# A change to a kernel

A Trainium2 kernel in raw Bass. Each change is traced through the code before it is run; then its result is given, and at the end why.

## The inputs

From the reference program:

~~~python
kernel_name = 'mk_xattn_ffn_d1_seqx_r8_e0f634'
~~~

The reference program's inputs, by name, type and shape:

~~~text
x: float32 [128, 64, 128]
ctx_1024: float32 [128, 64, 128]
mask_BxS2_bf0: bool [128, 64]
L0_xattn_Wq: float32 [128, 1024]
L0_xattn_Wk: float32 [128, 1024]
L0_xattn_Wv: float32 [128, 1024]
L0_xattn_Wo: float32 [1024, 128]
L0_xattn_bo: float32 [128]
L0_ffn_w_gate: float32 [512, 128]
L0_ffn_w_up: float32 [512, 128]
L0_ffn_w_down: float32 [128, 512]
~~~

## The kernel

This version passes the check below.

~~~python
import math
from contextlib import ExitStack
import numpy as np
import concourse.bass as bass
from concourse import mybir
F32 = mybir.dt.float32
F32R = mybir.dt.float32r
BF16 = mybir.dt.bfloat16
U8 = mybir.dt.uint8
ALU = mybir.AluOpType
ACT = mybir.ActivationFunctionType
AX = mybir.AxisListType.X
P = 128
FLT_MAX = float(np.finfo(np.float32).max)
ROUND = 1.5 * 2.0**23
EPS_LN = 1e-5
EPS_Q = 1e-5
QMAX = 127.0
def build(nc, x, ctx, mask, wq, wk, wv, wo, bo, w_gate, w_up, w_down, ident, causal, chooser, out):
    B, S, D = x.shape
    INNER = wq.shape[1]
    DH = 64
    H = INNER // DH
    HP = H // 2
    F = w_gate.shape[0]
    FB = F // P
    PAIRS = B * S // P
    GP = 4
    GROUPS = PAIRS // GP
    BODY = 2 * GP
    BODIES = PAIRS // BODY
    BANK = 512
    SCALE = DH ** -0.5
    assert D == P and 2 * S == P and H == 16 and PAIRS % BODY == 0 and F == BANK
    tok = lambda a: a.rearrange("b s d -> (b s) d").rearrange("(g q p) d -> g p q d", q=GP, p=P)
    x_g, ctx_g, out_g = tok(x), tok(ctx), tok(out)
    with ExitStack() as es:
        sb = lambda name, shape, dt=F32: es.enter_context(nc.sbuf_tensor(name, shape, dt))
        sem = lambda name: es.enter_context(nc.semaphore(name))
        ps = lambda name, n: es.enter_context(nc.psum_tensor(name, [P, n * BANK], F32))
        ps_s = ps("ps_s", 2)
        ps_kv = ps("ps_kv", 2)
        ps_a = ps("ps_a", 1)
        ps_b = ps("ps_b", 1)
        ps_g = ps("ps_g", 1)
        ps_u = ps("ps_u", 1)
        id_sb = sb("id_sb", [P, P])
        causal_sb = sb("causal_sb", [P, S])
        bo_sb = sb("bo_sb", [P, D])
        m_hi = sb("m_hi", [P, 2, HP, D], F32R)
        m_lo = sb("m_lo", [P, 2, HP, D], F32R)
        n_sb = sb("n_sb", [P, 2, HP, D])
        wg_t = sb("wg_t", [P, F], BF16)
        wu_t = sb("wu_t", [P, F], BF16)
        wd_t = sb("wd_t", [P, FB, D], BF16)
        ws = sb("ws", [P, 3])
        ws_rec = sb("ws_rec", [P, 3])
        ws_half = sb("ws_half", [P, 1])
        neg_half = sb("neg_half", [P, 1])
        neg_round = sb("neg_round", [P, 1])
        bias_sb = sb("bias_sb", [P, PAIRS, S])
        ctx_in = [sb(f"ctx_in{i}", [P, GP, D]) for i in range(2)]
        x_in = [sb(f"x_in{i}", [P, GP, D]) for i in range(2)]
        x_res = [sb(f"x_res{i}", [P, GP, D]) for i in range(2)]
        xn = [sb(f"xn{i}", [P, GP, D]) for i in range(2)]
        ctx_t = [sb(f"ctx_t{i}", [P, GP * P]) for i in range(2)]
        xn_t = [sb(f"xn_t{i}", [P, GP * P]) for i in range(2)]
        ct_hi = sb("ct_hi", [P, GP * P], F32R)
        ct_lo = sb("ct_lo", [P, GP * P], F32R)
        kp = [sb(f"kp{i}", [P, H, GP * P]) for i in range(2)]
        x1 = [sb(f"x1_{i}", [P, GP, D]) for i in range(2)]
        vp = [sb(f"vp{i}", [P, 2, HP, D]) for i in range(2)]
        prob = [sb(f"prob{i}", [P, H, S]) for i in range(2)]
        prob_t = sb("prob_t", [P, HP, P])
        row_max = [sb(f"row_max{i}", [P, H]) for i in range(2)]
        row_sum = sb("row_sum", [P, H])
        row_rec = [sb(f"row_rec{i}", [P, H]) for i in range(2)]
        st1, mv1, ve1, rs1 = sb("st1", [P, 6]), sb("mv1", [P, 2]), sb("ve1", [P, 1]), sb("rs1", [P, 1])
        st2, mv2, ve2, rs2 = sb("st2", [P, 6]), sb("mv2", [P, 2]), sb("ve2", [P, 1]), sb("rs2", [P, 1])
        xn2 = sb("xn2", [P, D])
        xq = sb("xq", [P, D])
        xq_t = sb("xq_t", [P, P], BF16)
        amax2, clip2, qs2 = sb("amax2", [P, 1]), sb("clip2", [P, 1]), sb("qs2", [P, 1])
        g_half = sb("g_half", [P, 4])
        h_scale = sb("h_scale", [P, 4])
        o_scale = sb("o_scale", [P, 4])
        tanh_sb = sb("tanh_sb", [P, F])
        gated = sb("gated", [P, F])
        hid = sb("hid", [P, F])
        hid_q = sb("hid_q", [P, F])
        hid_t = sb("hid_t", [P, FB, P], BF16)
        amax3, clip3, rec3, qs3 = (sb(n, [P, 1]) for n in ("amax3", "clip3", "rec3", "qs3"))
        scratch = kp[1][:, :, :].rearrange("p a b -> p (a b)")
        cut = lambda i, n=1024: scratch[:, i * 1024:i * 1024 + n]
        w_raw = [cut(0), cut(1), cut(2)]
        w_t = [cut(3 + i).rearrange("p (a d) -> p a d", d=D) for i in range(3)]
        wo_sb = cut(6).rearrange("p (a d) -> p a d", d=D)
        f_raw = kp[0][:, :, :].rearrange("p a b -> p (a b)")[:, 0:3 * F].rearrange("p (w f) -> p w f", w=3)
        tern = [hid, hid_q, gated]
        ones_sb = xn2
        f_sum = row_sum
        mask_u8 = sb("mask_u8", [2, PAIRS * S], U8)
        mask_bf = sb("mask_bf", [2, PAIRS * S], BF16)
        choose_f = sb("choose_f", [2, P])
        choose = sb("choose", [2, P], BF16)
        wqkv_in, wo_in, ffn_in, id_in, mask_in, small_in = (sem(n) for n in (
            "wqkv_in", "wo_in", "ffn_in", "id_in", "mask_in", "small_in"))
        ctx_loaded = [sem(f"ctx_loaded{i}") for i in range(2)]
        x_loaded = [sem(f"x_loaded{i}") for i in range(2)]
        xres_loaded = [sem(f"xres_loaded{i}") for i in range(2)]
        stored = [sem(f"stored{i}") for i in range(2)]
        const_set, absum_done, mean_ready, mean_done, tern_step = (sem(n) for n in (
            "const_set", "absum_done", "mean_ready", "mean_done", "tern_step"))
        wt_ready, wt_act, wt_dve, tern_t, tern_evac = (sem(n) for n in (
            "wt_ready", "wt_act", "wt_dve", "tern_t", "tern_evac"))
        m_ready, m_hi_done, m_lo_done, n_ready, n_done = (sem(n) for n in (
            "m_ready", "m_hi_done", "m_lo_done", "n_ready", "n_done"))
        mask_step, maskrow_ready, bias_done = sem("mask_step"), sem("maskrow_ready"), sem("bias_done")
        ctxt_ready, xnt_ready, k_ready, v_ready, scores_ready = (sem(n) for n in (
            "ctxt_ready", "xnt_ready", "k_ready", "v_ready", "scores_ready"))
        pt_ready, attn_ready, xqt_ready, gate_ready, up_ready, ht_ready, down_ready = (sem(n) for n in (
            "pt_ready", "attn_ready", "xqt_ready", "gate_ready", "up_ready", "ht_ready", "down_ready"))
        ctxt_evac, xnt_evac, k_evac, v_evac, pt_evac, xqt_evac, ht_evac, exp_done, tanh_done = (sem(n) for n in (
            "ctxt_evac", "xnt_evac", "k_evac", "v_evac", "pt_evac", "xqt_evac", "ht_evac", "exp_done", "tanh_done"))
        ctlo_ready, biased, max_done, sum_step, ln1_step, xn_ready = (sem(n) for n in (
            "ctlo_ready", "biased", "max_done", "sum_step", "ln1_step", "xn_ready"))
        x1_done, ln2_step, xq_ready, h_step, hq_ready, x2_done = (sem(n) for n in (
            "x1_done", "ln2_step", "xq_ready", "h_step", "hq_ready", "x2_done"))
        shifted, normed, rstd1_done, rstd2_done, xres_ready = (sem(n) for n in (
            "shifted", "normed", "rstd1_done", "rstd2_done", "xres_ready"))
        LN1_STEPS, LN2_STEPS, H_STEPS = 3, 9, 7
        def live(it, c, back=0):
            return not isinstance(it, int) or 0 <= BODY * it + c - back < PAIRS
        def group_ahead(it, c, n):
            return not isinstance(it, int) or 2 * it + c // GP + n < GROUPS
        def slots(eng, slot, tail):
            for c in range(BODY):
                slot(0, c)
            with eng.Fori(1, BODIES - 1) as it:
                for c in range(BODY):
                    slot(it, c)
            for c in range(BODY + tail):
                slot(BODIES - 1, c)
        block = es.enter_context(nc.Block())
        @block.sync
        def _(sp):
            sp.dma_start(id_sb[:], ident).then_inc(id_in, 16)
            for w, dst in zip((wq, wk, wv), w_raw):
                sp.dma_start(dst, w).then_inc(wqkv_in, 16)
            for w, t in enumerate((w_gate, w_up)):
                sp.dma_start(f_raw[:, w, :].rearrange("p (a d) -> p a d", d=D),
                             t.rearrange("(a p) d -> p a d", p=P)).then_inc(ffn_in, 16)
            sp.dma_start(f_raw[:, 2, :], w_down).then_inc(ffn_in, 16)
            sp.dma_start(wo_sb, wo.rearrange("(a p) e -> p a e", p=P)).then_inc(wo_in, 16)
            for g in range(2):
                sp.dma_start(x_in[g][:], x_g[g]).then_inc(x_loaded[g], 16)
                sp.dma_start(ctx_in[g][:], ctx_g[g]).then_inc(ctx_loaded[g], 16)
            sp.dma_start(mask_u8[:, :].rearrange("b (p j) -> b p j", j=S),
                         mask.rearrange("(p b) j -> b p j", b=2)).then_inc(mask_in, 16)
            sp.dma_start(causal_sb[:], causal).then_inc(small_in, 16)
            sp.dma_start(choose_f[:], chooser).then_inc(small_in, 16)
            sp.dma_start(bo_sb[:], bo.rearrange("(o d) -> o d", o=1).broadcast_to([P, D])).then_inc(small_in, 16)
            sp.dma_start(x_res[0][:], x_g[0]).then_inc(xres_loaded[0], 16)
            def group(it, par):
                g = 2 * it + par
                dyn = lambda v, k: v[g + k] if isinstance(it, int) else v[bass.ds(g + k, 1)].rearrange(
                    "o p q d -> (o p) q d")
                if group_ahead(it, par * GP, 2):
                    sp.wait_ge(xn_ready, GP * g + GP)
                    sp.dma_start(x_in[par][:], dyn(x_g, 2)).then_inc(x_loaded[par], 16)
                    sp.wait_ge(ctxt_ready, g + 1)
                    sp.dma_start(ctx_in[par][:], dyn(ctx_g, 2)).then_inc(ctx_loaded[par], 16)
                if group_ahead(it, par * GP, 1):
                    if not isinstance(it, int) or g:
                        sp.wait_ge(x1_done, GP * g)
                    sp.dma_start(x_res[1 - par][:], dyn(x_g, 1)).then_inc(xres_loaded[1 - par], 16)
                if not isinstance(it, int) or g:
                    sp.wait_ge(x2_done, GP * g)
                    sp.dma_start(dyn(out_g, -1), x1[1 - par][:]).then_inc(stored[1 - par], 16)
            for par in range(2):
                group(0, par)
            with sp.Fori(1, BODIES - 1) as it:
                for par in range(2):
                    group(it, par)
            for par in range(2):
                group(BODIES - 1, par)
            sp.wait_ge(x2_done, PAIRS)
            sp.dma_start(out_g[GROUPS - 1], x1[1][:]).then_inc(stored[1], 16)
            for i in range(2):
                sp.wait_ge(stored[i], 16 * BODIES)
        @block.tensor
        def _(pe):
            mm = nc.tensor.matmul
            banks = [ps_s[:, 0:BANK], ps_s[:, BANK:], ps_kv[:, 0:BANK], ps_kv[:, BANK:],
                     ps_a[:, :], ps_b[:, :], ps_g[:, :], ps_u[:, :]]
            pe.wait_ge(id_in, 16)
            pe.wait_ge(wqkv_in, 48)
            for w in range(3):
                for half in range(2):
                    for k in range(4):
                        a = 4 * half + k
                        t = nc.tensor.transpose(banks[2 * w + half][:, k * P:(k + 1) * P],
                                                w_raw[w][:, a * P:(a + 1) * P], id_sb[:])
                    t.then_inc(wt_ready, 1)
            pe.wait_ge(absum_done, 3)
            pe.wait_ge(const_set, 3)
            mm(ps_g[:, 0:3], ones_sb[:], f_sum[:, 0:3], start=True, stop=True).then_inc(mean_ready, 1)
            for w in range(3):
                pe.wait_ge(tern_step, 3 * w + 3)
                if w == 0:
                    pe.wait_ge(mean_done, 1)
                if w == 2:
                    pe.wait_ge(tern_evac, 1)
                dst = (ps_g, ps_u, ps_g)[w]
                for k in range(4):
                    t = nc.tensor.transpose(dst[:, k * P:(k + 1) * P], tern[w][:, k * P:(k + 1) * P], id_sb[:])
                t.then_inc(tern_t, 1)
            pe.wait_ge(wt_act, 3)
            pe.wait_ge(wt_dve, 3)
            for par in range(2):
                r = slice(DH * par, DH * par + DH)
                for half in range(2):
                    for k in range(4):
                        a = 4 * half + k
                        t = mm(banks[2 * par + half][:, k * P:(k + 1) * P], w_t[1][r, a, :], w_t[0][r, a, :],
                               start=True, stop=True)
                    t.then_inc(m_ready, 1)
            pe.wait_ge(wo_in, 16)
            pe.wait_ge(tern_evac, 3)
            for par in range(2):
                r = slice(DH * par, DH * par + DH)
                for half in range(2):
                    for k in range(4):
                        a = 4 * half + k
                        t = mm(banks[4 + 2 * par + half][:, k * P:(k + 1) * P], w_t[2][r, a, :], wo_sb[r, a, :],
                               start=True, stop=True)
                    t.then_inc(n_ready, 1)
            pe.wait_ge(mask_step, 2)
            for k in range(8):
                if k < 4:
                    pe.wait_ge(m_lo_done, k + 1)
                else:
                    pe.wait_ge(n_done, k - 3)
                mm(banks[k], choose[:], mask_bf[:, k * BANK:(k + 1) * BANK],
                   start=True, stop=True).then_inc(maskrow_ready, 1)
            def transpose_group(par):
                for src, dst, done in ((ctx_in, ps_b, ctxt_ready), (xn, ps_a, xnt_ready)):
                    for k in range(GP):
                        t = nc.tensor.transpose(dst[:, k * P:(k + 1) * P], src[par][:, k, :], id_sb[:])
                    t.then_inc(done, 1)
            def k_unit(h, bank):
                dst = ps_kv[:, bank * BANK:(bank + 1) * BANK]
                hi, lo = m_hi[:, h % 2, h // 2, :], m_lo[:, h % 2, h // 2, :]
                mm(dst, hi, ct_hi[:], start=True, stop=False)
                mm(dst, hi, ct_lo[:], start=False, stop=False)
                mm(dst, lo, ct_hi[:], start=False, stop=True).then_inc(k_ready, 1)
            pe.wait_ge(bias_done, 8)
            pe.wait_ge(ctx_loaded[0], 16)
            pe.wait_ge(xn_ready, GP)
            transpose_group(0)
            pe.wait_ge(ctxt_evac, 2)
            pe.wait_ge(ctlo_ready, 1)
            for h in range(H):
                if h >= 2:
                    pe.wait_ge(k_evac, h - 1)
                k_unit(h, h % 2)
            pe.wait_ge(ctx_loaded[1], 16)
            pe.wait_ge(xn_ready, 2 * GP)
            pe.wait_ge(xnt_evac, 1)
            transpose_group(1)
            def slot(it, c):
                s = BODY * it + c
                g, q, par = 2 * it + c // GP, c % GP, c // GP % 2
                def v_unit(u):
                    b, half = u // 2, u % 2
                    if live(it, c, 1) or u:
                        pe.wait_ge(v_evac, 4 * s + u)
                    for h2 in range(2):
                        t = mm(ps_kv[h2 * S:(h2 + 1) * S, 0:BANK],
                               ctx_t[par][:, q * P + b * S:q * P + b * S + S],
                               n_sb[:, h2, 4 * half:4 * half + 4, :].rearrange("p a e -> p (a e)"),
                               start=True, stop=True)
                    t.then_inc(v_ready, 1)
                def v_and_k(units):
                    for u in units:
                        if live(it, c):
                            v_unit(u)
                            if group_ahead(it, c, 1):
                                if q == 0 and u == 0:
                                    pe.wait_ge(ctlo_ready, g + 2)
                                pe.wait_ge(k_evac, 16 + 4 * s + u)
                                k_unit(4 * q + u, 1)
                if live(it, c):
                    if q == 0:
                        pe.wait_ge(k_evac, 16 * g + 16)
                        pe.wait_ge(xnt_evac, g + 1)
                    if live(it, c, 1):
                        pe.wait_ge(biased, s)
                    for half in range(2):
                        for b in range(2):
                            cols = slice(q * P + b * S, q * P + b * S + S)
                            t = mm(ps_s[b * S:(b + 1) * S, half * BANK:(half + 1) * BANK], xn_t[par][:, cols],
                                   kp[par][:, half * 8:half * 8 + 8, cols], start=True, stop=True)
                    t.then_inc(scores_ready, 1)
                if live(it, c, 2):
                    if live(it, c, 3):
                        pe.wait_ge(h_step, H_STEPS * (s - 3) + 2)
                    pe.wait_ge(xq_ready, s - 1)
                    nc.tensor.transpose(ps_u[:, 0:P], xq[:], id_sb[:]).then_inc(xqt_ready, 1)
                if live(it, c) and q == 0 and group_ahead(it, c, 1):
                    pe.wait_ge(ctxt_evac, 2 * g + 4)
                    pe.wait_ge(xnt_evac, g + 2)
                if live(it, c, 3):
                    pe.wait_ge(hq_ready, s - 2)
                    for k in range(FB):
                        t = nc.tensor.transpose(ps_b[:, k * P:(k + 1) * P], hid_q[:, k * P:(k + 1) * P], id_sb[:])
                    t.then_inc(ht_ready, 1)
                def prob_transposes(half, dst):
                    for k in range(4):
                        a = 4 * half + k
                        t = nc.tensor.transpose(
                            dst[:, k * P:(k + 1) * P],
                            prob[(c - 1) % 2][:, 2 * a:2 * a + 2, :].rearrange("p h j -> p (h j)"), id_sb[:])
                    t.then_inc(pt_ready, 1)
                if live(it, c, 1):
                    pe.wait_ge(normed, s)
                    if live(it, c, 2):
                        pe.wait_ge(x1_done, s - 1)
                    prob_transposes(0, ps_a)
                if live(it, c, 3):
                    pe.wait_ge(ht_evac, s - 2)
                    for k in range(FB):
                        t = mm(ps_g[:, 0:D], hid_t[:, k, :], wd_t[:, k, :], start=(k == 0), stop=(k == FB - 1))
                    t.then_inc(down_ready, 1)
                if live(it, c, 1):
                    prob_transposes(1, ps_b)
                v_and_k((0, 1))
                if live(it, c, 1):
                    pe.wait_ge(pt_evac, 2 * s)
                    pe.wait_ge(v_evac, 4 * s)
                    for a in range(HP):
                        for b in range(2):
                            t = mm(ps_a[b * S:(b + 1) * S, 0:D], prob_t[:, a, b * S:(b + 1) * S],
                                   vp[(c - 1) % 2][:, b, a, :], start=(a == 0), stop=(a == HP - 1))
                    t.then_inc(attn_ready, 1)
                if live(it, c, 2):
                    pe.wait_ge(xqt_evac, s - 1)
                    if live(it, c, 3):
                        pe.wait_ge(x2_done, s - 2)
                    mm(ps_g[:, :], xq_t[:], wg_t[:], start=True, stop=True).then_inc(gate_ready, 1)
                    mm(ps_u[:, :], xq_t[:], wu_t[:], start=True, stop=True).then_inc(up_ready, 1)
                v_and_k((2, 3))
                if live(it, c) and q == GP - 1 and group_ahead(it, c, 2):
                    pe.wait_ge(ctx_loaded[par], 16 * (it + 2))
                    pe.wait_ge(xn_ready, GP * g + 3 * GP)
                    pe.wait_ge(x1_done, s)
                    transpose_group(par)
            slots(pe, slot, 4 - 1)
        @block.scalar
        def _(act):
            copy = lambda dst, src, **kw: nc.scalar.activation(dst, src, ACT.Copy, **kw)
            banks = [ps_s[:, 0:BANK], ps_s[:, BANK:], ps_kv[:, 0:BANK], ps_kv[:, BANK:],
                     ps_a[:, :], ps_b[:, :], ps_g[:, :], ps_u[:, :]]
            flat = lambda t: t.rearrange("p a d -> p (a d)")
            for w in range(3):
                act.wait_ge(wt_ready, 2 * w + 1)
                copy(flat(w_t[w][:, 0:4, :]), banks[2 * w]).then_inc(wt_act, 1)
            for w, dst in enumerate((wg_t[:, :], wu_t[:, :], flat(wd_t[:, :, :]))):
                act.wait_ge(tern_t, w + 1)
                copy(dst, (ps_g, ps_u, ps_g)[w][:, :]).then_inc(tern_evac, 1)
            for k in range(4):
                act.wait_ge(m_ready, k + 1)
                copy(flat(m_hi[:, k // 2, 4 * (k % 2):4 * (k % 2) + 4, :]), banks[k], scale=SCALE).then_inc(m_hi_done, 1)
            for k in range(4):
                act.wait_ge(n_ready, k + 1)
                copy(flat(n_sb[:, k // 2, 4 * (k % 2):4 * (k % 2) + 4, :]), banks[4 + k]).then_inc(n_done, 1)
            def take_group(par, g):
                act.wait_ge(ctxt_ready, g + 1)
                copy(ctx_t[par][:], ps_b[:, :]).then_inc(ctxt_evac, 1)
                copy(ct_hi[:], ps_b[:, :]).then_inc(ctxt_evac, 1)
                act.wait_ge(xnt_ready, g + 1)
                copy(xn_t[par][:], ps_a[:, :]).then_inc(xnt_evac, 1)
            def take_k(par, h, n, bank):
                act.wait_ge(k_ready, n)
                copy(kp[par][:, h, :], ps_kv[:, bank * BANK:(bank + 1) * BANK]).then_inc(k_evac, 1)
            take_group(0, 0)
            for h in range(H):
                take_k(0, h, h + 1, h % 2)
            take_group(1, 1)
            def slot(it, c):
                s = BODY * it + c
                g, q, par = 2 * it + c // GP, c % GP, c // GP % 2
                def v_and_k(units):
                    for u in units:
                        if live(it, c):
                            b, half = u // 2, u % 2
                            act.wait_ge(v_ready, 4 * s + u + 1)
                            copy(flat(vp[c % 2][:, b, 4 * half:4 * half + 4, :]), ps_kv[:, 0:BANK]).then_inc(v_evac, 1)
                            if group_ahead(it, c, 1):
                                take_k(1 - par, 4 * q + u, 16 + 4 * s + u + 1, 1)
                if live(it, c, 2):
                    act.wait_ge(xqt_ready, s - 1)
                    nc.scalar.activation(xq_t[:], ps_u[:, 0:P], ACT.Identity, bias=neg_round[:]).then_inc(xqt_evac, 1)
                if live(it, c, 3):
                    act.wait_ge(ht_ready, s - 2)
                    nc.scalar.activation(flat(hid_t[:, :, :]), ps_b[:, :], ACT.Identity,
                                         bias=neg_round[:]).then_inc(ht_evac, 1)
                if live(it, c, 1):
                    for half, src in enumerate((ps_a, ps_b)):
                        act.wait_ge(pt_ready, 2 * s - 1 + half)
                        copy(flat(prob_t[:, 4 * half:4 * half + 4, :]), src[:, :]).then_inc(pt_evac, 1)
                v_and_k((0, 1))
                if live(it, c):
                    act.wait_ge(shifted, s + 1)
                    nc.scalar.activation(prob[c % 2][:], prob[c % 2][:], ACT.Exp).then_inc(exp_done, 1)
                if live(it, c, 2):
                    act.wait_ge(gate_ready, s - 1)
                    act.wait_ge(ln2_step, LN2_STEPS * (s - 1))
                    nc.scalar.activation(tanh_sb[:], ps_g[:, :], ACT.Tanh,
                                         scale=g_half[:, (c - 2) % 4:(c - 2) % 4 + 1]).then_inc(tanh_done, 1)
                v_and_k((2, 3))
                if live(it, c) and q == GP - 1 and group_ahead(it, c, 2):
                    take_group(par, g + 2)
            slots(act, slot, 3)
        @block.vector
        def _(dve):
            v = nc.vector
            v.memset(ones_sb[:], 1.0).then_inc(const_set, 1)
            v.memset(neg_half[:], -0.5).then_inc(const_set, 1)
            v.memset(neg_round[:], -ROUND).then_inc(const_set, 1)
            dve.wait_ge(ffn_in, 48)
            for w in range(3):
                v.tensor_reduce(f_sum[:, w:w + 1], f_raw[:, w, :], AX, ALU.add,
                                apply_absolute_value=True).then_inc(absum_done, 1)
            banks = [ps_s[:, 0:BANK], ps_s[:, BANK:], ps_kv[:, 0:BANK], ps_kv[:, BANK:],
                     ps_a[:, :], ps_b[:, :], ps_g[:, :], ps_u[:, :]]
            flat = lambda t: t.rearrange("p a d -> p (a d)")
            for w in range(3):
                dve.wait_ge(wt_ready, 2 * w + 2)
                v.tensor_copy(flat(w_t[w][:, 4:8, :]), banks[2 * w + 1]).then_inc(wt_dve, 1)
            dve.wait_ge(mean_ready, 1)
            v.tensor_scalar(ws[:], ps_g[:, 0:3], 1.0 / (F * D), EPS_Q, ALU.mult, ALU.max).then_inc(mean_done, 1)
            dve.wait_ge(mean_done, 1)
            v.reciprocal(ws_rec[:], ws[:]).then_inc(mean_done, 1)
            v.tensor_scalar(ws_half[:], ws[:, 0:1], 0.5, None, ALU.mult).then_inc(mean_done, 1)
            dve.wait_ge(mean_done, 3)
            for w in range(3):
                v.tensor_scalar(tern[w][:], f_raw[:, w, :], ws_rec[:, w:w + 1], ROUND,
                                ALU.mult, ALU.add).then_inc(tern_step, 1)
                dve.wait_ge(tern_step, 3 * w + 1)
                v.tensor_scalar(tern[w][:], tern[w][:], ROUND, 1.0, ALU.subtract, ALU.min).then_inc(tern_step, 1)
                dve.wait_ge(tern_step, 3 * w + 2)
                v.tensor_scalar(tern[w][:], tern[w][:], -1.0, None, ALU.max).then_inc(tern_step, 1)
            dve.wait_ge(mask_in, 16)
            dve.wait_ge(small_in, 48)
            v.tensor_copy(mask_bf[:], mask_u8[:]).then_inc(mask_step, 1)
            v.tensor_copy(choose[:], choose_f[:]).then_inc(mask_step, 1)
            for k in range(4):
                dve.wait_ge(m_hi_done, k + 1)
                v.scalar_tensor_tensor(flat(m_lo[:, k // 2, 4 * (k % 2):4 * (k % 2) + 4, :]), banks[k], SCALE,
                                       flat(m_hi[:, k // 2, 4 * (k % 2):4 * (k % 2) + 4, :]).bitcast(F32),
                                       ALU.mult, ALU.subtract).then_inc(m_lo_done, 1)
            def ln1_stats(par, q, t, first):
                if first is not None:
                    dve.wait_ge(x_loaded[par], first)
                v.bn_stats(st1[:], x_in[par][:, q, :]).then_inc(ln1_step, 1)
            def ln1_aggregate(t):
                v.bn_aggr(mv1[:], st1[:]).then_inc(ln1_step, 1)
                dve.wait_ge(ln1_step, LN1_STEPS * t + 2)
                v.tensor_scalar(ve1[:], mv1[:, 1:2], EPS_LN, None, ALU.add).then_inc(ln1_step, 1)
            def ln1_apply(par, q, t):
                dve.wait_ge(rstd1_done, t + 1)
                v.tensor_scalar(xn[par][:, q, :], x_in[par][:, q, :], mv1[:, 0:1], rs1[:],
                                ALU.subtract, ALU.mult).then_inc(xn_ready, 1)
            def split_ctx(par, g):
                dve.wait_ge(ctxt_evac, 2 * g + 2)
                v.tensor_tensor(ct_lo[:], ctx_t[par][:], ct_hi[:].bitcast(F32), ALU.subtract).then_inc(ctlo_ready, 1)
            for t in range(GP):
                ln1_stats(0, t, t, 16 if t == 0 else None)
                dve.wait_ge(ln1_step, LN1_STEPS * t + 1)
                ln1_aggregate(t)
                ln1_apply(0, t, t)
            for k in range(8):
                dve.wait_ge(maskrow_ready, k + 1)
                n = BANK // S
                v.scalar_tensor_tensor(bias_sb[:, k * n:(k + 1) * n, :],
                                       banks[k].rearrange("p (n j) -> p n j", j=S), -FLT_MAX,
                                       causal_sb[:].rearrange("p (o j) -> p o j", o=1).broadcast_to([P, n, S]),
                                       ALU.mult, ALU.min).then_inc(bias_done, 1)
            split_ctx(0, 0)
            for t in range(GP, 2 * GP):
                ln1_stats(1, t - GP, t, 16 if t == GP else None)
                dve.wait_ge(ln1_step, LN1_STEPS * t + 1)
                ln1_aggregate(t)
                ln1_apply(1, t - GP, t)
            def slot(it, c):
                s = BODY * it + c
                g, q, par = 2 * it + c // GP, c % GP, c // GP % 2
                if live(it, c):
                    dve.wait_ge(scores_ready, s + 1)
                    pair_bias = bias_sb[:, s:s + 1, :] if isinstance(it, int) else bias_sb[:, bass.ds(s, 1), :]
                    v.tensor_tensor(prob[c % 2][:], ps_s[:, :].rearrange("p (h j) -> p h j", j=S),
                                    pair_bias.broadcast_to([P, H, S]), ALU.add).then_inc(biased, 1)
                    dve.wait_ge(biased, s + 1)
                    v.tensor_reduce(row_max[c % 2][:], prob[c % 2][:], AX, ALU.max).then_inc(max_done, 1)
                if live(it, c, 3):
                    dve.wait_ge(h_step, H_STEPS * (s - 2))
                    dve.wait_ge(down_ready, s - 2)
                    d = (c - 3) % BODY
                    o = x1[d // GP][:, d % GP, :]
                    v.scalar_tensor_tensor(o, ps_g[:, 0:D], o_scale[:, d % 4:d % 4 + 1], o,
                                           ALU.mult, ALU.add).then_inc(x2_done, 1)
                if live(it, c) and q == 0 and group_ahead(it, c, 1):
                    split_ctx(1 - par, g + 1)
                if live(it, c) and group_ahead(it, c, 2):
                    ln1_stats(par, q, s + BODY, 16 * (it + 2) if q == 0 else None)
                    dve.wait_ge(ln1_step, LN1_STEPS * (s + BODY) + 1)
                if live(it, c):
                    dve.wait_ge(exp_done, s + 1)
                    v.tensor_reduce(row_sum[:], prob[c % 2][:], AX, ALU.add).then_inc(sum_step, 1)
                    if group_ahead(it, c, 2):
                        ln1_aggregate(s + BODY)
                    dve.wait_ge(sum_step, 2 * s + 1)
                    v.reciprocal(row_rec[c % 2][:], row_sum[:]).then_inc(sum_step, 1)
                norm, ffn = live(it, c, 1), live(it, c, 2)
                d = (c - 1) % BODY
                kn, kf = d % 4, (c - 2) % 4
                n, f = LN2_STEPS * (s - 1), H_STEPS * (s - 2)
                x1_d = x1[d // GP][:, kn, :]
                if norm:
                    if kn == 0:
                        if isinstance(it, int):
                            gd = (s - 1) // GP
                            dve.wait_ge(xres_ready, gd + 1)
                            if gd >= 2:
                                dve.wait_ge(stored[gd % 2], 16 * (gd // 2))
                        else:
                            dve.wait_ge(xres_ready, 2 * it + d // GP + 1)
                            dve.wait_ge(stored[d // GP], 16 * it)
                    dve.wait_ge(attn_ready, s)
                    v.tensor_tensor(x1_d, ps_a[:, 0:D], x_res[d // GP][:, kn, :], ALU.add).then_inc(x1_done, 1)
                    dve.wait_ge(x1_done, s)
                    v.bn_stats(st2[:], x1_d).then_inc(ln2_step, 1)
                    dve.wait_ge(ln2_step, n + 1)
                if ffn:
                    dve.wait_ge(tanh_done, s - 1)
                    v.scalar_tensor_tensor(gated[:], tanh_sb[:], 1.0, ps_g[:, :], ALU.add, ALU.mult).then_inc(h_step, 1)
                if norm:
                    v.bn_aggr(mv2[:], st2[:]).then_inc(ln2_step, 1)
                    dve.wait_ge(ln2_step, n + 2)
                    v.tensor_scalar(ve2[:], mv2[:, 1:2], EPS_LN, None, ALU.add).then_inc(ln2_step, 1)
                if ffn:
                    dve.wait_ge(h_step, f + 1)
                    dve.wait_ge(up_ready, s - 1)
                    v.tensor_tensor(hid[:], gated[:], ps_u[:, :], ALU.mult).then_inc(h_step, 1)
                if norm:
                    dve.wait_ge(rstd2_done, s)
                    v.tensor_scalar(xn2[:], x1_d, mv2[:, 0:1], rs2[:], ALU.subtract, ALU.mult).then_inc(ln2_step, 1)
                if ffn:
                    dve.wait_ge(h_step, f + 2)
                    v.tensor_reduce(amax3[:], hid[:], AX, ALU.max, apply_absolute_value=True).then_inc(h_step, 1)
                if norm:
                    dve.wait_ge(ln2_step, n + 4)
                    v.tensor_reduce(amax2[:], xn2[:], AX, ALU.max, apply_absolute_value=True).then_inc(ln2_step, 1)
                if ffn:
                    dve.wait_ge(h_step, f + 3)
                    v.tensor_scalar(clip3[:], amax3[:], h_scale[:, kf:kf + 1], EPS_Q, ALU.mult, ALU.max).then_inc(h_step, 1)
                if norm:
                    dve.wait_ge(ln2_step, n + 5)
                    v.tensor_scalar(clip2[:], amax2[:], EPS_Q, 1.0 / QMAX, ALU.max, ALU.mult).then_inc(ln2_step, 1)
                if ffn:
                    dve.wait_ge(h_step, f + 4)
                    v.reciprocal(rec3[:], clip3[:]).then_inc(h_step, 1)
                if norm:
                    dve.wait_ge(ln2_step, n + 6)
                    v.reciprocal(qs2[:], clip2[:]).then_inc(ln2_step, 1)
                if ffn:
                    dve.wait_ge(h_step, f + 5)
                    v.tensor_scalar(qs3[:], rec3[:], h_scale[:, kf:kf + 1], QMAX, ALU.mult, ALU.mult).then_inc(h_step, 1)
                if norm:
                    v.tensor_scalar(g_half[:, kn:kn + 1], clip2[:], ws_half[:], None, ALU.mult).then_inc(ln2_step, 1)
                    dve.wait_ge(ln2_step, n + 7)
                    if ffn:
                        dve.wait_ge(xqt_ready, s - 1)
                    v.tensor_scalar(xq[:], xn2[:], qs2[:], ROUND, ALU.mult, ALU.add).then_inc(xq_ready, 1)
                if ffn:
                    dve.wait_ge(h_step, f + 6)
                    if live(it, c, 3):
                        dve.wait_ge(ht_ready, s - 2)
                    v.tensor_scalar(hid_q[:], hid[:], qs3[:], ROUND, ALU.mult, ALU.add).then_inc(hq_ready, 1)
                    v.tensor_scalar(o_scale[:, kf:kf + 1], clip3[:], ws[:, 2:3], 1.0 / QMAX,
                                    ALU.mult, ALU.mult).then_inc(h_step, 1)
                if norm:
                    dve.wait_ge(ln2_step, n + 8)
                    v.tensor_scalar(h_scale[:, kn:kn + 1], g_half[:, kn:kn + 1], clip2[:], ws[:, 1:2],
                                    ALU.mult, ALU.mult).then_inc(ln2_step, 1)
                if live(it, c) and group_ahead(it, c, 2):
                    ln1_apply(par, q, s + BODY)
            slots(dve, slot, 3)
        @block.gpsimd
        def _(pool):
            p = nc.gpsimd
            def rstd(dst, src, done):
                p.tensor_tensor(dst[:], src[:], neg_half[:], ALU.pow).then_inc(done, 1)
            def residual(par, g, loaded):
                pool.wait_ge(xres_loaded[par], loaded)
                p.tensor_tensor(x_res[par][:], x_res[par][:],
                                bo_sb[:].rearrange("p (o d) -> p o d", o=1).broadcast_to([P, GP, D]),
                                ALU.add).then_inc(xres_ready, 1)
            pool.wait_ge(const_set, 3)
            for t in range(2 * GP):
                pool.wait_ge(ln1_step, LN1_STEPS * (t + 1))
                rstd(rs1, ve1, rstd1_done)
            pool.wait_ge(small_in, 48)
            def slot(it, c):
                s = BODY * it + c
                q, par = c % GP, c // GP % 2
                rows = lambda t: t[:].rearrange("p (h o) -> p h o", o=1).broadcast_to([P, H, S])
                if live(it, c) and q == 0:
                    residual(par, 2 * it + par, 16 * (it + 1))
                if live(it, c):
                    pool.wait_ge(max_done, s + 1)
                    p.tensor_tensor(prob[c % 2][:], prob[c % 2][:], rows(row_max[c % 2]),
                                    ALU.subtract).then_inc(shifted, 1)
                if live(it, c) and group_ahead(it, c, 2):
                    pool.wait_ge(ln1_step, LN1_STEPS * (s + BODY + 1))
                    rstd(rs1, ve1, rstd1_done)
                if live(it, c):
                    pool.wait_ge(sum_step, 2 * s + 2)
                    p.tensor_tensor(prob[c % 2][:], prob[c % 2][:], rows(row_rec[c % 2]),
                                    ALU.mult).then_inc(normed, 1)
                if live(it, c, 1):
                    pool.wait_ge(ln2_step, LN2_STEPS * (s - 1) + 3)
                    rstd(rs2, ve2, rstd2_done)
            slots(pool, slot, 3)
_INS = ["x", "ctx_1024", "mask_BxS2_bf0", "L0_xattn_Wq", "L0_xattn_Wk", "L0_xattn_Wv", "L0_xattn_Wo",
        "L0_xattn_bo", "L0_ffn_w_gate", "L0_ffn_w_up", "L0_ffn_w_down"]
def kernel(**inputs):
    import concourse.bacc as bacc
    from concourse.bass_utils import run_bass_kernel_spmd
    nc = bacc.Bacc("TRN2", target_bir_lowering=False, num_devices=1)
    arrays, args = {}, []
    for name in _INS:
        a = np.ascontiguousarray(inputs[name])
        arrays[f"in_{name}"] = a
    S = inputs["x"].shape[1]
    i, j = np.arange(P)[:, None] % S, np.arange(S)[None, :]
    arrays["c_ident"] = np.eye(P, dtype=np.float32)
    arrays["c_causal"] = np.where(j > i, -FLT_MAX, 0.0).astype(np.float32)
    arrays["c_chooser"] = (np.arange(P)[None, :] // S == np.arange(2)[:, None]).astype(np.float32)
    for name, a in arrays.items():
        args.append(nc.dram_tensor(name, a.shape, mybir.dt.from_np(a.dtype), kind="ExternalInput").ap())
    out = nc.dram_tensor("out", inputs["x"].shape, F32, kind="ExternalOutput").ap()
    build(nc, *args, out)
    r = run_bass_kernel_spmd(nc, [arrays], core_ids=[0])
    return r.results[0]["out"]
~~~

## The check

Each version is built for the chip and then run in the instruction-level simulator with its race detector on. The run must end, and the outputs must be finite and agree with the reference within bounds. A version can fail by a data race, a semaphore race, a deadlock, NaN or inf, wrong values, a read of memory that it has not written, or a refusal by the build. The simulator fills memory that was never written with NaN and refuses most reads of bytes that still belong to an earlier tile.

## Change 1, to the kernel above

~~~diff
--- before.py
+++ after.py
@@ -327,28 +327,33 @@
                     if live(it, c, 2):
                         pe.wait_ge(x1_done, s - 1)
                     prob_transposes(0, ps_a)
+                if live(it, c, 2):
+                    pe.wait_ge(xqt_evac, s - 1)
+                    mm(ps_g[:, :], xq_t[:], wg_t[:], start=True, stop=True).then_inc(gate_ready, 1)
+                    mm(ps_u[:, :], xq_t[:], wu_t[:], start=True, stop=True).then_inc(up_ready, 1)
+                if live(it, c, 1):
+                    if live(it, c, 3):
+                        pe.wait_ge(ht_evac, s - 2)
+                    prob_transposes(1, ps_b)
+                v_and_k((0,))
                 if live(it, c, 3):
                     pe.wait_ge(ht_evac, s - 2)
+                    if live(it, c, 1):
+                        pe.wait_ge(pt_evac, 2 * s - 1)
                     for k in range(FB):
-                        t = mm(ps_g[:, 0:D], hid_t[:, k, :], wd_t[:, k, :], start=(k == 0), stop=(k == FB - 1))
+                        t = mm(ps_a[:, D:2 * D], hid_t[:, k, :], wd_t[:, k, :], start=(k == 0), stop=(k == FB - 1))
                     t.then_inc(down_ready, 1)
-                if live(it, c, 1):
-                    prob_transposes(1, ps_b)
-                v_and_k((0, 1))
+                v_and_k((1,))
                 if live(it, c, 1):
                     pe.wait_ge(pt_evac, 2 * s)
                     pe.wait_ge(v_evac, 4 * s)
+                    if live(it, c, 3):
+                        pe.wait_ge(x2_done, s - 2)
                     for a in range(HP):
                         for b in range(2):
                             t = mm(ps_a[b * S:(b + 1) * S, 0:D], prob_t[:, a, b * S:(b + 1) * S],
                                    vp[(c - 1) % 2][:, b, a, :], start=(a == 0), stop=(a == HP - 1))
                     t.then_inc(attn_ready, 1)
-                if live(it, c, 2):
-                    pe.wait_ge(xqt_evac, s - 1)
-                    if live(it, c, 3):
-                        pe.wait_ge(x2_done, s - 2)
-                    mm(ps_g[:, :], xq_t[:], wg_t[:], start=True, stop=True).then_inc(gate_ready, 1)
-                    mm(ps_u[:, :], xq_t[:], wu_t[:], start=True, stop=True).then_inc(up_ready, 1)
                 v_and_k((2, 3))
                 if live(it, c) and q == GP - 1 and group_ahead(it, c, 2):
                     pe.wait_ge(ctx_loaded[par], 16 * (it + 2))
@@ -390,14 +395,14 @@
             def slot(it, c):
                 s = BODY * it + c
                 g, q, par = 2 * it + c // GP, c % GP, c // GP % 2
-                def v_and_k(units):
-                    for u in units:
-                        if live(it, c):
-                            b, half = u // 2, u % 2
-                            act.wait_ge(v_ready, 4 * s + u + 1)
-                            copy(flat(vp[c % 2][:, b, 4 * half:4 * half + 4, :]), ps_kv[:, 0:BANK]).then_inc(v_evac, 1)
-                            if group_ahead(it, c, 1):
-                                take_k(1 - par, 4 * q + u, 16 + 4 * s + u + 1, 1)
+                def take_v(u):
+                    if live(it, c):
+                        b, half = u // 2, u % 2
+                        act.wait_ge(v_ready, 4 * s + u + 1)
+                        copy(flat(vp[c % 2][:, b, 4 * half:4 * half + 4, :]), ps_kv[:, 0:BANK]).then_inc(v_evac, 1)
+                def take_k_quarter(u):
+                    if live(it, c) and group_ahead(it, c, 1):
+                        take_k(1 - par, 4 * q + u, 16 + 4 * s + u + 1, 1)
                 if live(it, c, 2):
                     act.wait_ge(xqt_ready, s - 1)
                     nc.scalar.activation(xq_t[:], ps_u[:, 0:P], ACT.Identity, bias=neg_round[:]).then_inc(xqt_evac, 1)
@@ -409,16 +414,21 @@
                     for half, src in enumerate((ps_a, ps_b)):
                         act.wait_ge(pt_ready, 2 * s - 1 + half)
                         copy(flat(prob_t[:, 4 * half:4 * half + 4, :]), src[:, :]).then_inc(pt_evac, 1)
-                v_and_k((0, 1))
-                if live(it, c):
-                    act.wait_ge(shifted, s + 1)
-                    nc.scalar.activation(prob[c % 2][:], prob[c % 2][:], ACT.Exp).then_inc(exp_done, 1)
                 if live(it, c, 2):
                     act.wait_ge(gate_ready, s - 1)
                     act.wait_ge(ln2_step, LN2_STEPS * (s - 1))
                     nc.scalar.activation(tanh_sb[:], ps_g[:, :], ACT.Tanh,
                                          scale=g_half[:, (c - 2) % 4:(c - 2) % 4 + 1]).then_inc(tanh_done, 1)
-                v_and_k((2, 3))
+                take_v(0)
+                take_k_quarter(0)
+                take_v(1)
+                if live(it, c):
+                    act.wait_ge(shifted, s + 1)
+                    nc.scalar.activation(prob[c % 2][:], prob[c % 2][:], ACT.Exp).then_inc(exp_done, 1)
+                take_k_quarter(1)
+                for u in (2, 3):
+                    take_v(u)
+                    take_k_quarter(u)
                 if live(it, c) and q == GP - 1 and group_ahead(it, c, 2):
                     take_group(par, g + 2)
             slots(act, slot, 3)
@@ -503,31 +513,54 @@
                                     pair_bias.broadcast_to([P, H, S]), ALU.add).then_inc(biased, 1)
                     dve.wait_ge(biased, s + 1)
                     v.tensor_reduce(row_max[c % 2][:], prob[c % 2][:], AX, ALU.max).then_inc(max_done, 1)
+                ffn, ahead = live(it, c, 2), live(it, c) and group_ahead(it, c, 2)
+                kf, f = (c - 2) % 4, H_STEPS * (s - 2)
+                if ahead:
+                    ln1_stats(par, q, s + BODY, 16 * (it + 2) if q == 0 else None)
+                    dve.wait_ge(ln1_step, LN1_STEPS * (s + BODY) + 1)
+                if ffn:
+                    dve.wait_ge(tanh_done, s - 1)
+                    v.scalar_tensor_tensor(gated[:], tanh_sb[:], 1.0, ps_g[:, :], ALU.add, ALU.mult).then_inc(h_step, 1)
+                if ahead:
+                    ln1_aggregate(s + BODY)
+                if ffn:
+                    dve.wait_ge(h_step, f + 1)
+                    dve.wait_ge(up_ready, s - 1)
+                    v.tensor_tensor(hid[:], gated[:], ps_u[:, :], ALU.mult).then_inc(h_step, 1)
                 if live(it, c, 3):
                     dve.wait_ge(h_step, H_STEPS * (s - 2))
                     dve.wait_ge(down_ready, s - 2)
                     d = (c - 3) % BODY
                     o = x1[d // GP][:, d % GP, :]
-                    v.scalar_tensor_tensor(o, ps_g[:, 0:D], o_scale[:, d % 4:d % 4 + 1], o,
+                    v.scalar_tensor_tensor(o, ps_a[:, D:2 * D], o_scale[:, d % 4:d % 4 + 1], o,
                                            ALU.mult, ALU.add).then_inc(x2_done, 1)
+                if ffn:
+                    dve.wait_ge(h_step, f + 2)
+                    v.tensor_reduce(amax3[:], hid[:], AX, ALU.max, apply_absolute_value=True).then_inc(h_step, 1)
+                    dve.wait_ge(h_step, f + 3)
+                    v.tensor_scalar(clip3[:], amax3[:], h_scale[:, kf:kf + 1], EPS_Q, ALU.mult, ALU.max).then_inc(h_step, 1)
+                    dve.wait_ge(h_step, f + 4)
+                    v.reciprocal(rec3[:], clip3[:]).then_inc(h_step, 1)
+                    dve.wait_ge(h_step, f + 5)
+                    v.tensor_scalar(qs3[:], rec3[:], h_scale[:, kf:kf + 1], QMAX, ALU.mult, ALU.mult).then_inc(h_step, 1)
+                if ahead:
+                    ln1_apply(par, q, s + BODY)
+                if ffn:
+                    dve.wait_ge(h_step, f + 6)
+                    if live(it, c, 3):
+                        dve.wait_ge(ht_ready, s - 2)
+                    v.tensor_scalar(hid_q[:], hid[:], qs3[:], ROUND, ALU.mult, ALU.add).then_inc(hq_ready, 1)
                 if live(it, c) and q == 0 and group_ahead(it, c, 1):
                     split_ctx(1 - par, g + 1)
-                if live(it, c) and group_ahead(it, c, 2):
-                    ln1_stats(par, q, s + BODY, 16 * (it + 2) if q == 0 else None)
-                    dve.wait_ge(ln1_step, LN1_STEPS * (s + BODY) + 1)
                 if live(it, c):
                     dve.wait_ge(exp_done, s + 1)
                     v.tensor_reduce(row_sum[:], prob[c % 2][:], AX, ALU.add).then_inc(sum_step, 1)
-                    if group_ahead(it, c, 2):
-                        ln1_aggregate(s + BODY)
                     dve.wait_ge(sum_step, 2 * s + 1)
                     v.reciprocal(row_rec[c % 2][:], row_sum[:]).then_inc(sum_step, 1)
-                norm, ffn = live(it, c, 1), live(it, c, 2)
-                d = (c - 1) % BODY
-                kn, kf = d % 4, (c - 2) % 4
-                n, f = LN2_STEPS * (s - 1), H_STEPS * (s - 2)
-                x1_d = x1[d // GP][:, kn, :]
-                if norm:
+                if live(it, c, 1):
+                    d = (c - 1) % BODY
+                    kn, n = d % 4, LN2_STEPS * (s - 1)
+                    x1_d = x1[d // GP][:, kn, :]
                     if kn == 0:
                         if isinstance(it, int):
                             gd = (s - 1) // GP
@@ -543,59 +576,28 @@
                     v.bn_stats(st2[:], x1_d).then_inc(ln2_step, 1)
                     dve.wait_ge(ln2_step, n + 1)
                 if ffn:
-                    dve.wait_ge(tanh_done, s - 1)
-                    v.scalar_tensor_tensor(gated[:], tanh_sb[:], 1.0, ps_g[:, :], ALU.add, ALU.mult).then_inc(h_step, 1)
-                if norm:
+                    v.tensor_scalar(o_scale[:, kf:kf + 1], clip3[:], ws[:, 2:3], 1.0 / QMAX,
+                                    ALU.mult, ALU.mult).then_inc(h_step, 1)
+                if live(it, c, 1):
                     v.bn_aggr(mv2[:], st2[:]).then_inc(ln2_step, 1)
                     dve.wait_ge(ln2_step, n + 2)
                     v.tensor_scalar(ve2[:], mv2[:, 1:2], EPS_LN, None, ALU.add).then_inc(ln2_step, 1)
-                if ffn:
-                    dve.wait_ge(h_step, f + 1)
-                    dve.wait_ge(up_ready, s - 1)
-                    v.tensor_tensor(hid[:], gated[:], ps_u[:, :], ALU.mult).then_inc(h_step, 1)
-                if norm:
                     dve.wait_ge(rstd2_done, s)
                     v.tensor_scalar(xn2[:], x1_d, mv2[:, 0:1], rs2[:], ALU.subtract, ALU.mult).then_inc(ln2_step, 1)
-                if ffn:
-                    dve.wait_ge(h_step, f + 2)
-                    v.tensor_reduce(amax3[:], hid[:], AX, ALU.max, apply_absolute_value=True).then_inc(h_step, 1)
-                if norm:
                     dve.wait_ge(ln2_step, n + 4)
                     v.tensor_reduce(amax2[:], xn2[:], AX, ALU.max, apply_absolute_value=True).then_inc(ln2_step, 1)
-                if ffn:
-                    dve.wait_ge(h_step, f + 3)
-                    v.tensor_scalar(clip3[:], amax3[:], h_scale[:, kf:kf + 1], EPS_Q, ALU.mult, ALU.max).then_inc(h_step, 1)
-                if norm:
                     dve.wait_ge(ln2_step, n + 5)
                     v.tensor_scalar(clip2[:], amax2[:], EPS_Q, 1.0 / QMAX, ALU.max, ALU.mult).then_inc(ln2_step, 1)
-                if ffn:
-                    dve.wait_ge(h_step, f + 4)
-                    v.reciprocal(rec3[:], clip3[:]).then_inc(h_step, 1)
-                if norm:
                     dve.wait_ge(ln2_step, n + 6)
                     v.reciprocal(qs2[:], clip2[:]).then_inc(ln2_step, 1)
-                if ffn:
-                    dve.wait_ge(h_step, f + 5)
-                    v.tensor_scalar(qs3[:], rec3[:], h_scale[:, kf:kf + 1], QMAX, ALU.mult, ALU.mult).then_inc(h_step, 1)
-                if norm:
                     v.tensor_scalar(g_half[:, kn:kn + 1], clip2[:], ws_half[:], None, ALU.mult).then_inc(ln2_step, 1)
                     dve.wait_ge(ln2_step, n + 7)
                     if ffn:
                         dve.wait_ge(xqt_ready, s - 1)
                     v.tensor_scalar(xq[:], xn2[:], qs2[:], ROUND, ALU.mult, ALU.add).then_inc(xq_ready, 1)
-                if ffn:
-                    dve.wait_ge(h_step, f + 6)
-                    if live(it, c, 3):
-                        dve.wait_ge(ht_ready, s - 2)
-                    v.tensor_scalar(hid_q[:], hid[:], qs3[:], ROUND, ALU.mult, ALU.add).then_inc(hq_ready, 1)
-                    v.tensor_scalar(o_scale[:, kf:kf + 1], clip3[:], ws[:, 2:3], 1.0 / QMAX,
-                                    ALU.mult, ALU.mult).then_inc(h_step, 1)
-                if norm:
                     dve.wait_ge(ln2_step, n + 8)
                     v.tensor_scalar(h_scale[:, kn:kn + 1], g_half[:, kn:kn + 1], clip2[:], ws[:, 1:2],
                                     ALU.mult, ALU.mult).then_inc(ln2_step, 1)
-                if live(it, c) and group_ahead(it, c, 2):
-                    ln1_apply(par, q, s + BODY)
             slots(dve, slot, 3)
         @block.gpsimd
         def _(pool):
~~~

### Trace

1. Hunks in diff order.
 - PE: gate/up move ahead of the second probability transposes and lose the `x2_done` wait. `prob_transposes(1, ps_b)` gains a `ht_evac` wait. `v_and_k((0, 1))` is split, with the down product between unit 0 and unit 1. Down moves from `ps_g[:, 0:D]` to `ps_a[:, D:2 * D]`, with a `pt_evac` wait. Attention gains an `x2_done` wait.
 - ACT: `v_and_k` becomes `take_v` and `take_k_quarter`; Tanh moves ahead of the V copies; Exp sits between `take_v(1)` and `take_k_quarter(1)`.
 - DVE, first part: `ln1_stats`, gated, `ln1_aggregate` and hid move ahead of the x2 update. x2 now reads `ps_a[:, D:2 * D]`. The rest of the FFN chain, `ln1_apply` and `hid_q` follow it, then `split_ctx`, then the row sum.
 - DVE, second part: the LN2 chain is no longer interleaved; `o_scale` sits after `bn_stats`.

2. Gate/up in `ps_g` and `ps_u` without `x2_done`. Who last read those banks? In slot s the previous readers are Tanh and gated (`ps_g`) and hid (`ps_u`) for pair s-3. The xq transpose earlier in the slot has `pe.wait_ge(h_step, H_STEPS * (s - 3) + 2)`, which is met only after hid of pair s-3, and gated waited for `tanh_done`. With s=3 the wait is h_step 2, the two increments of pair 0. Down no longer touches `ps_g`, so dropping that wait is sound. The `ps_u[:, 0:P]` read is closed by `xqt_evac, s - 1`.

3. Down in `ps_a`. Does it overrun the first half of the probability transposes? `pe.wait_ge(pt_evac, 2 * s - 1)`: at s=3 that is 5, meaning pairs 0 and 1 in full (4) plus half 0 of pair 2, so ACT has read `ps_a`. In the tail, s=PAIRS+1 has no transposes, but `xq_ready, s - 1` equals PAIRS, and DVE issues that xq after its x1 read of `ps_a`. At s=PAIRS+2, `hq_ready` = PAIRS comes from a DVE instruction issued after the x2 read of slot PAIRS+1; the Trainium skill describes that queue as strict FIFO. No overrun there.

4. Attention writes `ps_a[:, 0:D]` while x2 reads columns D:2D of the same bank. The skill's PSUM page makes any such overlap in one bank and quadrant a collision, whatever the columns. `pe.wait_ge(x2_done, s - 2)` precedes the attention matmuls: slot s performs x2 for pair s-3, the (s-2)th increment. The attention `start` also clears the bank's written-bits, but the down group has already ended. The next slot's transposes wait for `x1_done, s - 1`, and x2 of the earlier pair was already waited for. Ordered.

5. Semaphore counts on `h_step`. Order per pair: gated 1, hid 2, amax3 3, clip3 4, rec3 5, qs3 6, o_scale 7. x2 waits for `H_STEPS * (s - 2)`, now after two increments of pair s-2; but hid has already waited for f+1 = 7(s-2)+1, which includes the previous `o_scale`. All increments come from one engine. The counts hold.

6. ACT order. Tanh in slot s needs `gate_ready, s - 1` (PE, before V unit 0) and `ln2_step` 9(s-1), finished in DVE slot s-1. Before Tanh stand both `prob_t` copies; PE issues `prob_transposes(1, ps_b)` after gate/up, waiting only for `ht_evac`, which ACT produces earlier in the same slot. Exp needs `shifted`, which follows from `max_done` early in the DVE slot. PE unit 2 needs `k_evac` from `take_k_quarter(1)`, after Exp; that does not wait on anything later in PE. No cycle arises in these lines.

7. The x loads. At s=4g DVE needs `x_loaded` for group g+2. SP issues it in its step g, after step g-1's `x2_done, GP * (g - 1)`, which is s-4; x2 reached s-3 in the previous slot. At slot 0, SP step 0 needs only `xn_ready` 4, met in the prologue. `ln1_apply` needs `rstd1_done`; Pool reaches it after `shifted`, which needs early DVE work and, at q == 0, the `x_res` load, and `ln1_aggregate` now precedes. Closed.

8. The split of `v_and_k` around down. Unit 0 contains, for a first pair of a group:
 `if q == 0 and u == 0: pe.wait_ge(ctlo_ready, g + 2)`.
 Who raises that count, and can DVE get there while PE stands at unit 0? `ctlo_ready` is raised by `split_ctx`: once in the prologue, then once per q == 0 slot that has a group ahead. In DVE the order is now gated, hid, x2, amax3 through `hid_q`, then `split_ctx(1 - par, g + 1)`. x2 has `dve.wait_ge(down_ready, s - 2)`. PE issues that slot's down after `v_and_k((0,))`.

9. First trips by hand.
 - s=0: q=0, g=0. PE unit 0 waits for ctlo_ready 2. DVE slot 0 has neither ffn nor x2 (pair -3 is not live), so it reaches `split_ctx(1, 1)` after `ctxt_evac` 4, which the ACT prologue supplies. Count becomes 2; PE proceeds.
 - s=1, 2: no q == 0 wait.
 - s=3: q=3. Down is live for pair 0; unit 0 has no ctlo wait. down_ready becomes 1; DVE x2 waits for 1. Passes. At the end of the slot PE runs `transpose_group(0)` for group 2.
 - s=4: c=4, q=0, g=1, pair 1 is due for x2. PE: V unit 0 is issued, then the wait for ctlo_ready 3; the count is 2 (prologue and slot 0). DVE slot 4: gated and hid for pair 2 pass, since gate/up were issued earlier; then x2 waits for down_ready 2, and the count is 1. The second down increment is behind PE's wait; the third ctlo increment is behind DVE's wait.

10. Can another engine break it? `ctlo_ready` is incremented only in `split_ctx` on DVE, and `down_ready` only by the down product on PE. Each queue takes its waits in order, so neither can pass. Before the change, down stood ahead of `v_and_k((0, 1))`, so x2 and then `split_ctx` could finish. `group_ahead(0, 4, 1)` is 0+1+1=2 < GROUPS, so both lines are present at slot 4 for any count above two groups; the `Fori` over bodies presumes more than that.

11. Forecast: the PSUM moves to `ps_a` and the reordered `h_step` chain hold. The PE wait for `ctlo_ready` 3 and the DVE wait for `down_ready` 2 in slot 4 form a cycle on every schedule. Nothing in slots 0 to 3 was found to fail earlier, so the run should hang at the fifth pair.

Verdict before the run: it deadlocks (chance of passing: 3 in 100).

### Result

The version deadlocked.

~~~text
DeadlockException: Deadlock detected!
simulate(): machine quiescent with 35 timeline(s) still parked — deadlock:
  core 0 I-2701: parked on SemWait { wait: SyncWait { sync_type: semaphore, id: 134, ant_name: Some("k_ready"), wait_mode: sem_ge_imm, wait_value: Some(33), wait_reg: None }, receive_overhead_ns: 8 }
  core 0 I-3803: parked on SemWait { wait: SyncWait { sync_type: semaphore, id: 143, ant_name: Some("down_ready"), wait_mode: sem_ge_imm, wait_value: Some(2), wait_reg: None }, receive_overhead_ns: 7 }
[cut]
~~~

## Trying a fix

Step 9 found this fault. DVE is parked on `down_ready` 2 in slot 4; the `k_ready` 33 wait is ACT's `take_k_quarter(0)` there, 16 + 16 + 0 + 1, starved by PE's `ctlo_ready` 3 wait. The repair issues `split_ctx` before the x2 wait.

~~~diff
--- before.py
+++ after.py
@@ -528,4 +528,6 @@
                     dve.wait_ge(up_ready, s - 1)
                     v.tensor_tensor(hid[:], gated[:], ps_u[:, :], ALU.mult).then_inc(h_step, 1)
+                if live(it, c) and q == 0 and group_ahead(it, c, 1):
+                    split_ctx(1 - par, g + 1)
                 if live(it, c, 3):
                     dve.wait_ge(h_step, H_STEPS * (s - 2))
@@ -551,6 +553,4 @@
                         dve.wait_ge(ht_ready, s - 2)
                     v.tensor_scalar(hid_q[:], hid[:], qs3[:], ROUND, ALU.mult, ALU.add).then_inc(hq_ready, 1)
-                if live(it, c) and q == 0 and group_ahead(it, c, 1):
-                    split_ctx(1 - par, g + 1)
                 if live(it, c):
                     dve.wait_ge(exp_done, s + 1)
~~~

`split_ctx` then needs only `ctxt_evac`, raised by ACT at the end of the previous slot; gated and hid before it need gate/up, issued ahead of V unit 0. That evacuation also follows the last K unit reading the old `ct_lo`, so the earlier write is safe. Counts are unchanged. The remaining risk is a fault beyond slot 4, chiefly in the shared `ps_a` bank or the tail; none was found. Chance of passing: 88 in 100.

The patched version passed the check.

The run confirms that issuing `split_ctx` before the x2 wait removes the cycle and that no second fault stood behind it in the simulator; the patched version was not run on a chip. The patch cures the fault and adds no wait. It gives up only the place of `split_ctx` behind `hid_q`: in slots with `q == 0`, x2 and the rest of the FFN chain now queue behind it. Issuing down before `v_and_k((0,))` on PE would also break the cycle, at the cost of the split around down.

## Why change 1 failed

The deciding rule comes from the code: each engine takes its waits in program order, so a wait cannot be met by an increment that stands behind another engine's wait, when that wait in turn needs an increment behind the first. Before the change, down stood ahead of `v_and_k((0, 1))` on PE, so x2 could finish and DVE reached `split_ctx`. A chip would hang too, since the cycle lies in the program's own semaphores (not run).

The trace in hindsight. Steps 8 and 9 decided it, and both hold. The result shows DVE parked where step 9 put it. The patched version keeps the `ps_a` placement, the gate/up move and the `h_step` order, so its pass supports steps 2 to 5 in the simulator, though no run tested those hunks alone. Step 10's remark that there are more than two groups can also be read from the mask loop: it takes 8 * 512 columns of `mask_bf`, whose width is `PAIRS * S` with S = 64, so there are at least 64 pairs, or 16 groups.

To carry over. When an instruction that raises a semaphore is moved behind a wait on its engine, list what that wait's producer must pass first on its own engine, and check the first slot where both conditions hold (here `q == 0` with a pair already due for x2).
